# A change to a kernel

A Trainium2 kernel in raw Bass. Each change is traced through the code before it is run; then its result is given, and at the end why.

## The kernel

This version passes the check below. Parts that the changes do not touch are left out, as marked.

~~~python
from contextlib import ExitStack
import concourse.bass as bass
from concourse import mybir
F32 = mybir.dt.float32
F32R = mybir.dt.float32r
F16 = mybir.dt.float16
BF16 = mybir.dt.bfloat16
ALU = mybir.AluOpType
ACT = mybir.ActivationFunctionType
AX_X = mybir.AxisListType.X
P = 128
EPS = 1e-6
QUANT_EPS = 1e-5
ROUND = 12582912.0
def build(nc, x, cond, w, out):
    B, S, D = x.shape
    C = cond.shape[1]
    F = w["gate_w"].shape[0]
    H = 16
    DH = D // H
    SCALE = (H / D) ** 0.5
    KD = D // P
    KF = F // P
    TT = S // P
    HT = P // DH
    NPART = 3
    KROWS = 6 * DH
    VW = 2 * DH
    Q_PARTS = (0, 1, 2, 0, 1, 0)
    K_PARTS = (0, 0, 0, 1, 1, 2)
    NCH = 2 * KF
    HALF = S // 2
    STEPS = 2 * H
    Z_SQ0, Z_XN0, Z_SQ1, Z_XN1 = 1, 2, (22, 23, 24, 25), 26
    T_XT1, T_H1, T_HH1, T_HL1 = 3, 4, 5, 5
    T_QK, T_V = (7, 8, 10, 11), (12, 13)
    T_MAX = 18
# ... lines 38 to 45 stand in the diff
    T_DOWN = [t + 2 for t in T_GH]
# ... lines 47 to 59 stand in the diff
    Z_REST = 22
    W_TURN = {T_XT1: (0, 3), T_QK[1]: (3, 8), T_QK[2]: (8, 9)}
    W_HI = {T_HH1: (0, 3), T_QK[1] + 2: (3, 8), T_QK[3] + 1: (8, 9)}
    W_LO = {T_HH1: (0, 3), T_QK[1] + 2: (3, 8), T_QK[3] + 2: (8, 9)}
    for n in range(4):
        W_TURN[T_MAX + n] = W_HI[T_MAX + n] = W_LO[T_MAX + n] = (9 + n, 10 + n)
    with ExitStack() as ctx:
        def sb(name, shape, dt=F32):
            return ctx.enter_context(nc.sbuf_tensor(name, shape, dt))
        def ps(name, shape, dt=F32):
            return ctx.enter_context(nc.psum_tensor(name, shape, dt))
        def sem(name):
            return ctx.enter_context(nc.semaphore(name))
        parts_d = nc.dram_tensor("parts_d", (B, 2, NPART, D, S), BF16).ap()
# ... lines 74 to 80 stand in the diff
        wdown = sb("wdown", [P, KF, D], BF16)
        ident = sb("ident", [P, P], F32)
        ident_bf = sb("ident_bf", [P, P], BF16)
        ones = sb("ones", [P, P], F32)
        half_pow = sb("half_pow", [P, TT], F32)
        condr = sb("condr", [B, C])
        condT = sb("condT", [C, B])
        p32 = sb("p32", [P, NP_BUF, 2 * S])
        p32_flat = p32[:, :, :].rearrange("p n t -> p (n t)")
        table = sb("table", [P, NSC * KD, B])
        cur = sb("cur", [P, 2, NSC * KD])
# ... lines 92 to 96 left out
        xr = sb("xr", [P, TT, D])
        x1 = sb("x1", [P, TT, D])
        al = sb("al", [P, 3 * D])
        arow = al[0:B, :]
        obrow = xr[0:B, 0, :]
        xn = sb("xn", [P, TT, D])
        stat = sb("stat", [P, 2, 3, TT])
        h32 = sb("h32", [P, KD, S])
        hp_at = nc.sbuf_base
        hp = [sb(f"hp{i}", [P, KD, S], F32R) for i in range(2)]
        hs = [sb(f"hs{i}", [P, KD, S], F32R) for i in range(2)]
# ... lines 108 to 115 stand in the diff
        negmax = sb("negmax", [P, H, TT])
        shift32 = sb("shift32", [GROUP * TT, P])
        shift3 = sb("shift3", [GROUP * TT, NPART, P], BF16)
        oraw = sb("oraw", [P, S])
        orec = sb("orec", [P, TT, GROUP])
        o = sb("o", [P, TT, D])
        oT = hs
        th = sb("th", [P, 2, HALF])
        ug = sb("ug", [P, 2, HALF])
        xt = [t[:, :, :].rearrange("p n t -> p (n t)") for t in (th, ug)]
        xn_flat = xn[:, :, :].rearrange("p t d -> p (t d)")
        rest = xt + [xn_flat[:, 0:S], xn_flat[:, S:2 * S]]
        a32 = sb("a32", [P, 2, HALF])
        a2 = [sb(f"a2{i}", [P, 2, HALF], F32R) for i in range(2)]
        v1_flat = v1[:, :, :, :].rearrange("p t h w -> p (t h w)")
        n_cw = len(KINDS) * KD * C
        cw = v1_flat[:, 0:n_cw].rearrange("p (n k c) -> p n k c", n=len(KINDS), k=KD)
        raw_o = v1_flat[:, n_cw:n_cw + KD * D].rearrange("p (n i) -> p n i", i=D)
        a32_flat = a32[:, :, :].rearrange("p n t -> p (n t)")
        x1_flat = x1[:, :, :].rearrange("p t d -> p (t d)")
# ... lines 136 to 142 stand in the diff
        raw_up = [v0_flat.rearrange("p (n i) -> p n i", i=D), raw_hp[:, :].rearrange("p (n i) -> p n i", i=D)]
        raw_down = raw_hp[:, 0:KD * F]
        tern = xn_flat.bitcast(BF16)[:, 0:KD * F]
# ... lines 146 to 152 stand in the diff
        qi = [v0_flat.bitcast(BF16)[:, F * n:F * (n + 1)] for n in range(2)]
        qT = [v0_flat.bitcast(BF16)[:, F * (2 + n):F * (3 + n)] for n in range(2)]
        qs = sb("qs", [P, TT, 4])
        stage_q = qst[:, :, :].rearrange("p h t -> p (h t)").bitcast(F32)
        raw_qkv = stage_q[:, 0:3 * KD * D].rearrange("p (n i) -> p n i", i=D)
        raw_gh = p32_flat[:, 0:2 * KF * D].rearrange("p (n i) -> p n i", i=D)
        raw_out = p32_flat[:, 2 * KF * D:2 * KF * D + KD * F].rearrange("p (n i) -> p n i", i=F)
        core = ps("core", [P, 4, 512])
        smb = [core[:, n, :] for n in range(2)]
        stb = [core[:, 2 + n, :] for n in range(2)]
        core_flat = core[:, :, :].rearrange("p a b -> p (a b)")
# ... lines 164 to 170 left out
        wbank = gen + [pvb]
        first_bank = [smb[0], pvb, smb[1], stb[0], stb[1], smb[0], pvb, smb[1], stb[0], pvb, gen[1], gen[0], gen[2]]
        up_bank = smb
        tern_bank = [smb[n].bitcast(BF16) for n in range(2)]
        def two_banks(b, pair):
            return (0, 2) if b == B - 1 else pair
        def gh_bank(b, n):
            return gen[0] if b == B - 1 else gen[n % 2]
        qkv_bank = [smb[1], stb[0], stb[1]]
        names = """past raw_gate_load raw_hidden_load raw_out_load raw_up0_load raw_up1_load raw_down_load raw_qkv_load raw_o_load cond_load cond2_load ob_load ident_set consts_set cond_t cond_tc cw_t cw_tc cw2_t cw2_tc
# ... lines 181 to 187 stand in the diff
        gh_mm tanh_ u_ a_ ah a_lo y_mm yt x2_ x2_st
        wsum wsum_mm wq_ tern tern_t_ tern_c up_t up_hi up_lo
        x2_ld0 x2_ld1 x2_ld2 x2_ld3 xr_ld0 xr_ld1 xr_ld2 xr_ld3 out_st0 out_st1 out_st2 out_st3
# ... lines 191 to 201 stand in the diff
            if not isinstance(b, int):
                eng.sem_inc(s["past"], 1)
        def run_pipeline(eng, iteration):
            for i in range(-1, B + 1):
                iteration(i, i >= 1, 0 <= i < B, i + 1 < B)
        def ahead(i, z, z_first, z_later):
            b = 0 if (i, z) == (-1, z_first) else i + 2 if z == z_later else B
            return [b] if b < B else []
        def timeline(i, prev, here, prep):
            there = (prep, here, prev)
            def at(z, t):
                return [i + 1 - t // STEPS] if t % STEPS == z and there[t // STEPS] else []
            def stream(z, t0):
                third = next(n for n in range(3) if t0 <= z + n * STEPS < t0 + STEPS)
                return [(i + 1 - third, z + third * STEPS - t0)] if there[third] else []
            return at, stream
# ... lines 218 to 220 left out
        HALVES = [1] * (STEPS - Z_TILES) + [2 if Z_WHOLE[0] <= z < Z_WHOLE[1] else 1 for z in range(STEPS)]
# ... lines 222 to 227 left out
        def run_between(i, z, first_half, second_half):
            n = z - Z_TILES if i == B - 1 else z + STEPS - Z_TILES if i == B else -1
# ... lines 230 to 240 left out
                     [t[:, :, :].rearrange("p k n -> p (k n)")[:, 512 * g:512 * g + 512] for t in dst])
                    for g in range(len(tiles) // 4)]
        def cols(raw):
            return lambda r, k: raw[:, r, k * P:(k + 1) * P]
        WG_QKV = groups(cols(raw_qkv), 3 * KD, KD, wqkv)
        WG = (groups(cols(raw_o), KD, KD, wo)
              + groups(cols(raw_gh), 2 * KF, KD, wgh)
              + groups(cols(raw_out), KD, KF, wout))
        assert len(first_bank) == len(WG)
        WG_UP = groups(lambda r, k: raw_up[r // KF][:, r % KF, k * P:(k + 1) * P], 2 * KF, KD, wup)
# ... lines 251 to 268 stand in the diff
                need(sp, name, per, b, k)
                past(sp, b)
            sp.dma_start(condr[:, :], cond).then_inc(s["cond_load"], 16)
            for i, n in enumerate(KINDS[:NFIRST]):
                sp.dma_start(cw[:, i, :, :], w[n].rearrange("(k p) c -> p k c", p=P)).then_inc(s["cond_load"], 16)
            sp.wait_ge(s["xa_load"], 16)
            sp.dma_start(raw_o, w["W_o"].rearrange("(r p) i -> p r i", p=P)).then_inc(s["raw_o_load"], 16)
            for i, n in enumerate(("gate", "hidden")):
                sp.dma_start(raw_gh[:, KF * i:KF * i + KF, :], w[f"{n}_w"].rearrange("(r p) i -> p r i", p=P)).then_inc(s[f"raw_{n}_load"], 16)
            sp.dma_start(raw_out, w["out_w"].rearrange("(r p) i -> p r i", p=P)).then_inc(s["raw_out_load"], 16)
# ... lines 279 to 292 stand in the diff
                sp.wait_ge(s["qk_m"], 1)
                first_part(sp, 0, 1, "first_qm")
                sp.wait_ge(s["qkv_t"], len(WG_QKV))
                sp.wait_ge(s["first_qh"], 16)
                first_rows(sp, qst, 0, Q_PARTS, 0)
                sp.wait_ge(s["qk_l"], 1)
                first_part(sp, 0, 2, "parts0_st")
                sp.wait_ge(s["qk_l"], 2)
                first_part(sp, 1, 2, "parts1_st")
                sp.wait_ge(s["first_qm"], 16)
                first_rows(sp, qst, 0, Q_PARTS, 1)
                sp.wait_ge(s["parts0_st"], 16)
# ... lines 305 to 321 stand in the diff
                sp.dma_start(parts_d[bass.ds(b, 1), j % 2, :, (j // 2) * P:(j // 2 + 1) * P, :].rearrange("o n p t -> p (o n) t"),
                             qk3[:, j % 2, :, :]).then_inc(s[f"parts{j % 2}_st"], 16)
            def load_xa(b):
                need_sp("sq1", TT, b, 0)
                need_sp("xn1", TT, b, 0)
                sp.dma_start(xa[:, :, :], rows_of(x, b)).then_inc(s["xa_load"], 16)
            def load_xr(b):
                need_sp("x1_", 2, b, 0)
                if b == 0:
                    sp.wait_ge(s["row_ob"], 1)
                sp.dma_start(xr[:, :, :], rows_of(x, b)).then_inc(s["xr_load"], 16)
            def store_x2(b):
                need_sp("x2_", 2, b, 2)
                sp.dma_start(rows_of(x2_d, b), x1[:, :, :]).then_inc(s["x2_st"], 16)
            def iteration(i, prev, here, prep):
                last, nxt = i - 1, i + 1
                if i == B - 1:
                    sp.wait_ge(s["v_mm"], TT // 2 * B)
                    sp.dma_start(raw_down.rearrange("p (r i) -> p r i", i=F), w["down_w"].rearrange("(r p) i -> p r i", p=P)).then_inc(s["raw_down_load"], 16)
                if not isinstance(i, int) or i >= 2:
                    store_x2(i - 2)
                if prev:
                    need_sp("yt", 2, last, 0)
                    need_sp("x1b", 1, last, 0)
                    if last == 0:
                        sp.wait_ge(s["alpha_stored"], 16)
                    sp.dma_start(al[:, :], alpha_d[bass.ds(last, 1), :].broadcast_to([P, 3 * D])).then_inc(s["al_load"], 16)
                if here:
                    shift(i, 1)
# ... lines 351 to 356 stand in the diff
                if i == -1:
                    first_stack()
                if here:
                    shift(i, 2)
                if prep:
                    if i != -1:
                        stack(nxt, 0)
                    store_parts(nxt, 2)
                    store_parts(nxt, 3)
# ... lines 366 to 378 stand in the diff
                        if n == 1:
                            sp.wait_ge(s["tern"], 1)
                        sp.dma_start(raw_up[n], w["up_w"][n * F:(n + 1) * F, :].rearrange("(r p) i -> p r i", p=P)).then_inc(s[f"raw_up{n}_load"], 16)
                    sp.wait_ge(s["xn1"], TT * B)
                    for b, t in [(0, t) for t in range(TT)]:
                        load_tile(b, t)
                for z in range(STEPS):
                    run_between(i, z, first_half, second_half)
                if prev and not here:
                    store_x2(last)
            def load_tile(b, t):
                if t == 0:
                    sp.wait_ge(s["x2_st"], 16 * (b + 1))
                need_sp("xn3", TT, b, t + 1 - TT)
                sp.dma_start(xa[:, t, :], tile_of(x2_d, b, t)).then_inc(s[f"x2_ld{t}"], 16)
            def tile_of(t, b, n):
                return t[bass.ds(b, 1), n * P:(n + 1) * P, :].rearrange("o p d -> p (o d)")
            def first_half(at):
# ... lines 397 to 399 left out
                for b, t in at(L_DOWN):
                    need_sp("final", TT, b, t + 1)
                    sp.dma_start(tile_of(out, b, t), x1_b[:, t, :]).then_inc(s[f"out_st{t}"], 16)
            def second_half(at):
                for b, t in at(0):
                    if b == 0 and t == 0:
                        sp.wait_ge(s["pv_mm"], NG * KT * B)
                    need_sp("final", TT, b, t + 1 - TT)
# ... lines 408 to 413 left out
        def _(pool):
# ... lines 415 to 422 left out
            pool.memset(v0[:, :, :, DH:VW], 1.0).then_inc(s["consts_set"], 1)
            pool.wait_ge(s["consts_set"], 3)
            def rstd(b, i):
                need(pool, f"sq{i}", TT, b, TT)
                past(pool, b)
                st = stat[:, i % 2]
                pool.tensor_scalar(st[:, 1, :], st[:, 0, :], 1.0 / D, EPS, ALU.mult, ALU.add).then_inc(s[f"ms{i}"], 1)
                need(pool, f"ms{i}", 1, b, 1)
                pool.tensor_tensor(st[:, 2, :], st[:, 1, :], half_pow[:, :], ALU.pow).then_inc(s[f"rs{i}"], 1)
# ... lines 432 to 435 left out
            def qk_parts(b, j):
                need(pool, "qk_m", 2 * KD, b, j + 1)
                if b == 0 and j >= 2:
                    pool.wait_ge(s[f"parts{j % 2}_st"], 16)
                pool.tensor_tensor(qk3[:, j % 2, 2, :], rest[j], qk3[:, j % 2, 1, :], ALU.subtract).then_inc(s["qk_l"], 1)
# ... lines 441 to 444 left out
            def second_residual(b, c):
                need(pool, "x1b", 1, b, 1)
                need(pool, "yt", 2, b, c + 1)
# ... lines 448 to 456 left out
            def iteration(i, *there):
                at, stream = timeline(i, *there)
                for z in range(STEPS):
                    for b in at(z, T_SQ2):
                        rstd(b, 2)
                    for n, t in enumerate(T_GH):
# ... lines 463 to 474 left out
                    for j, t in enumerate(T_QK):
                        for b in at(z, t + 2):
                            qk_parts(b, j)
                    if isinstance(i, int) and i == -1 and z == T_V[1] + 3:
                        pool.wait_ge(s["qk_l"], 2 * KD)
                        pool.memset(kst[KROWS:KROWS + NPART, :, :], 1.0).then_inc(s["kones"], 1)
                        pool.wait_ge(s["kones"], 1)
                    if i == -1 and z == Z_REST + 2:
                        pool.wait_ge(s["cw2_t"], 1)
                        pool.wait_ge(s["wt_t"], 1)
                        pool.memset(v1[:, :, :, DH:VW], 1.0).then_inc(s["v1_ones"], 1)
# ... lines 486 to 490 left out
                    for n, t in enumerate(T_GH):
# ... lines 492 to 523 left out
        def _(act):
# ... lines 525 to 529 left out
            for i, n in enumerate(("W_q", "W_k", "W_v")):
                act.dma_start(raw_qkv[:, KD * i:KD * i + KD, :], w[n].rearrange("(r p) i -> p r i", p=P)).then_inc(s["raw_qkv_load"], 16)
            def other_tables():
                act.wait_ge(s["cw2_t"], 1)
                act.copy(x1_flat[0:C, 0:(NSC - NFIRST) * D], core_flat[0:C, 2 * S:2 * S + (NSC - NFIRST) * D]).then_inc(s["cw2_tc"], 1)
# ... lines 535 to 546 left out
            def exp(b, m):
                for k in range(2):
                    need(act, "st_mm", 2 * STEPS, b, 2 * m + k + 1)
                    if k == 0:
                        need(act, "pv_mm", NG * KT, b, (m - NP_BUF) // 2 + 1)
                    act.activation(p32[:, ring(b, m), k * S:(k + 1) * S], stb[k], ACT.Exp, scale=SCALE).then_inc(s["exp_"], 1)
            def o_out(b, g):
                need(act, "pv_mm", NG * KT, b, KT * (g + 1))
                need(act, "o_tr", NG, b, g)
                act.copy(oraw[:, :], pvb[:, :]).then_inc(s["o_raw"], 1)
            def tanh(b, n):
                need(act, "gh_mm", NCH, b, n + 1)
                if n == 0:
                    need(act, "qk_l", 2 * KD, b + 2, 2)
# ... lines 561 to 566 left out
            def qk_high(b, j):
                need(act, "qk_mm", 2 * KD, b, j + 1)
                if b == 0 and j >= 2:
                    act.wait_ge(s[("first_qh", "first_kh")[j % 2]], 16)
                else:
                    need(act, f"parts{j % 2}_st", 16 * KD, b, 16 * (j // 2))
                act.copy(qk3[:, j % 2, 0, :], gen[QK_BANK[j]][:, :]).then_inc(s["qk_h"], 1)
                if (b, j) == (0, 1):
                    act.wait_ge(s["qk_h"], 2)
                    first_part(act, 1, 0, "first_kh")
            def v_high(b, j):
                need(act, "v_mm", TT // 2, b, j + 1)
                need(act, "pv_mm", NG * KT, b - 1, 0)
                if (b, j) == (1, 0):
                    act.wait_ge(s["v1_ones"], 1)
                act.copy(vbuf[b % 2][:, 2 * j:2 * j + 2, :, 0:DH], gen[V_BANK[j]][:, :].rearrange("p (t h d) -> p t h d", t=2, h=H)).then_inc(s["v_h"], 1)
            def qk_middle(b, j):
                need(act, "qk_r", 2 * KD, b, j + 1)
                if b == 0 and j >= 2:
                    act.wait_ge(s[("first_qm", "first_km")[j % 2]], 16)
                    act.wait_ge(s["qk_l"], j - 1)
                act.copy(qk3[:, j % 2, 1, :], rest[j]).then_inc(s["qk_m"], 1)
                if (b, j) == (0, 1):
                    act.wait_ge(s["qk_m"], 2)
# ... lines 591 to 596 left out
            def iteration(i, *there):
                at, stream = timeline(i, *there)
                for z in range(STEPS):
                    for b, m in stream(z, T_PV + 1):
                        if m % (2 * KT) == 2 * KT - 1:
                            o_out(b, m // (2 * KT))
                    for b in at(z, T_XN2 + 1):
                        xnorm_rest(b)
                    for j, t in enumerate(T_QK):
                        for b in at(z, t + 1):
                            qk_high(b, j)
                    for j, t in enumerate(T_V):
                        for b in at(z, t + 1):
                            v_high(b, j)
                    for n, t in enumerate(T_GH):
# ... lines 612 to 614 left out
                    for b, m in stream(z, T_ST):
                        exp(b, m)
                    for j, t in enumerate(T_QK):
                        for b in at(z, t + 2):
                            qk_middle(b, j)
                    for b in at(z, T_OT + 1):
# ... lines 621 to 623 left out
                    for b in at(z, T_HH1):
                        need(act, "v_mm", TT // 2, b, 0)
# ... lines 626 to 630 left out
                    if i == -1 and z == T_QK[1] + 2:
                        act.wait_ge(s["first_kh"], 16)
                        first_rows(act, kst, 1, K_PARTS, 0)
                        act.wait_ge(s["first_km"], 16)
                        first_rows(act, kst, 1, K_PARTS, 1)
# ... lines 636 to 643 left out
                    for n, t in enumerate(T_GH):
# ... lines 645 to 647 left out
                    for t in range(TT):
                        for b in ahead(i, z, Z_SQ0, Z_SQ1[t]):
                            need(act, "xa_load", 16, b, 16)
                            need(act, "qk_l", 2 * KD, b, 0)
                            need(act, "xt2", KD, b - 3, KD)
                            squares(b, 1, xa, t, t + 1)
                    for n, t in enumerate(T_GH):
# ... lines 655 to 658 left out
                    for n, zu in enumerate(Z_UP):
                        if (i, z) == (B - 1, zu):
                            split_up(n)
                    run_between(i, z, first_half, second_half)
            def split_up(n):
                act.wait_ge(s["up_t"], n + 1)
                act.copy(WG_UP[UP_ORDER[n]][1][0], up_bank[n % 2]).then_inc(s["up_hi"], 1)
            def first_half(at):
                for b, t in at(L_HH3):
                    if b == 0 and t == 0:
                        act.wait_ge(s["up_t"], len(WG_UP))
                    need(act, "h32_3", KD * TT, b, KD * (t + 1))
                    need(act, "v2_mm", 2 * TT, b, 2 * (t + 1 - TT))
                    a = slice(t * P, (t + 1) * P)
# ... lines 673 to 680 stand in the diff
                for b, t in at(0):
                    gelu(b, t, 0)
            def second_half(at):
                for b, t in at(0):
                    gelu(b, t, 1)
            def gelu(b, t, c):
                if (b, t, c) == (0, 0, 0):
                    act.wait_ge(s["pv_mm"], NG * KT * B)
                need(act, "g_mm", 2 * TT, b, 2 * t + c + 1)
                need(act, "hmul", 2 * TT, b, 2 * t + c - 1)
# ... lines 691 to 694 left out
        def _(dve):
# ... lines 696 to 734 left out
            def maxima(b, n):
                need(dve, "smax_mm", 2 * STEPS, b, n + 1)
                dve.tensor_reduce(negmax[:, n // TT, n % TT:n % TT + 1], smb[n % 2], AX_X, ALU.max, negate=True).then_inc(s["smax"], 1)
            def shift_parts(b, g):
                turned = smb[0][0:GROUP * TT, 0:P]
                need(dve, "shift_t", NG, b, g + 1)
                need(dve, "shift_st", 16 * NG, b, 16 * g)
                dve.tensor_copy(shift3[:, 0, :], turned).then_inc(s["shift_c"], 1)
                need(dve, "shift_c", 4 * NG, b, 4 * g + 1)
                dve.tensor_tensor(shift32[:, :], turned, shift3[:, 0, :], ALU.subtract).then_inc(s["shift_c"], 1)
                need(dve, "shift_c", 4 * NG, b, 4 * g + 2)
                dve.tensor_copy(shift3[:, 1, :], shift32[:, :]).then_inc(s["shift_c"], 1)
                need(dve, "shift_c", 4 * NG, b, 4 * g + 3)
                dve.tensor_tensor(shift3[:, 2, :], shift32[:, :], shift3[:, 1, :], ALU.subtract).then_inc(s["shift_c"], 1)
            def heads_out(b, g):
                need(dve, "o_tr", NG, b, g + 1)
                need(dve, "o_norm", NG, b, g)
                pv = pvb[:, :].rearrange("p (q h w) -> p q h w", q=TT, w=VW)
                dve.reciprocal(orec[:, :, :].unsqueeze(3), pv[:, :, :, DH:DH + 1]).then_inc(s["o_rec"], 1)
                need(dve, "o_rec", NG, b, g + 1)
                if g == 0:
                    need(dve, "o_t", KD, b, 0)
                dve.tensor_tensor(o[:, :, g * GROUP * DH:(g + 1) * GROUP * DH].rearrange("p q (h d) -> p q h d", d=DH), pv[:, :, :, 0:DH],
                                  orec[:, :, :].unsqueeze(3).broadcast_to([P, TT, GROUP, DH]), ALU.mult).then_inc(s["o_norm"], 1)
            def qk_rest(b, j):
                need(dve, "qk_h", 2 * KD, b, j + 1)
                dve.tensor_tensor(rest[j], gen[QK_BANK[j]][:, :], qk3[:, j % 2, 0, :], ALU.subtract).then_inc(s["qk_r"], 1)
# ... lines 762 to 765 left out
            def first_residual(b, c):
                if c == 0:
# ... lines 768 to 770 left out
                    need(dve, "qk_l", 2 * KD, b + 1, 2 * KD)
# ... lines 772 to 783 left out
            def second_scaling(b, c):
                need(dve, "y_mm", NCH, b, KF * (c + 1))
                scaled("yt", h32[:, c, :], gen[Y_BANK], D)
            def ternary_weights(step):
# ... lines 788 to 790 left out
                if step == 2:
                    dve.wait_ge(s["wsum_mm"], 1)
                    dve.tensor_scalar(wmean[:, :], smb[1][:, 0:1], 1.0 / (D * F), QUANT_EPS, ALU.mult, ALU.max).then_inc(s["wq_"], 1)
# ... lines 794 to 800 left out
                if step == 4:
                    dve.wait_ge(s["wq_"], 4)
                    dve.wait_ge(s["xt2"], KD * (B - 1))
                    dve.wait_ge(s["qk_l"], 2 * KD * B)
# ... lines 805 to 809 left out
            def split_up(n):
                hi, lo = WG_UP[UP_ORDER[n]][1]
                dve.wait_ge(s["up_hi"], n + 1)
                dve.tensor_tensor(lo, up_bank[n % 2], hi.bitcast(F32), ALU.subtract).then_inc(s["up_lo"], 1)
            def iteration(i, *there):
                at, stream = timeline(i, *there)
                for z in range(STEPS):
                    for b in at(z, T_DOWN[KF - 1] + 1):
                        second_scaling(b, 0)
                    for b, m in stream(z, T_PV + 2):
                        if m % (2 * KT) == 2 * KT - 1:
                            heads_out(b, m // (2 * KT))
                    for g, t in enumerate(T_TURN):
                        for b in at(z, t):
                            shift_parts(b, g)
                    for b, m in stream(z, T_MAX):
                        maxima(b, 2 * m)
                    for n, t in enumerate(T_GH):
# ... lines 828 to 830 left out
                    for b, m in stream(z, T_MAX):
# ... lines 832 to 836 left out
                    for b in ahead(i, z, Z_XN0, Z_XN1):
                        if b == 0:
                            dve.wait_ge(s["tab_copy"], 1)
                            dve.tensor_copy(cur[:, 0, 0:nf].unsqueeze(2), table[:, 0:nf, bass.ds(b, 1)]).then_inc(s["cur_set"], 1)
                        else:
                            if b == 1:
                                dve.wait_ge(s["tab2_copy"], 2)
                            dve.tensor_copy(cur[:, 0, :].unsqueeze(2), table[:, :, bass.ds(b, 1)]).then_inc(s["cur_set"], 1)
# ... lines 845 to 862 left out
                    for b in at(z, T_OT + 1):
                        o_low(b)
                    for j, t in enumerate(T_QK):
                        for b in at(z, t + 1):
                            qk_rest(b, j)
                    for b in at(z, T_XN2):
                        xnorm(b, 2, x1, TT // 2)
                        dve.tensor_copy(cur[:, 1, :].unsqueeze(2), table[:, :, bass.ds(b, 1)]).then_inc(s["cur2_set"], 1)
# ... lines 871 to 874 left out
                    for n, t in enumerate(T_GH):
# ... lines 876 to 878 left out
                    for n, zu in enumerate(Z_UP):
# ... lines 880 to 882 left out
            def norm_b(b, t):
                if t == 0:
                    need(dve, "h32_3", KD * TT, b, 0)
                    dve.tensor_copy(cur[:, 0, :].unsqueeze(2), table[:, :, bass.ds(b, 1)]).then_inc(s["cur_set"], 1)
                need(dve, "rs3", TT, b, t + 1)
                dve.tensor_scalar(xn_b[:, t, :], xa[:, t, :], stat[:, 1, 2, t:t + 1], None, ALU.mult).then_inc(s["xn3"], 1)
            def scale_b(b, t):
                if b == 0 and t == 0:
                    for n in range(2):
                        dve.wait_ge(s[f"parts{n}_st"], 16 * KD * B)
# ... lines 893 to 898 left out
            def h_mul(b, t, c):
                need(dve, "gelu", 2 * TT, b, 2 * t + c + 1)
                need(dve, "v2_mm", 2 * TT, b, 2 * t + c + 1)
                dve.tensor_tensor(hb[t % 2][:, c * S:(c + 1) * S], stb[c], ge[:, c, :], ALU.mult).then_inc(s["hmul"], 1)
# ... lines 903 to 943 left out
        def _(pe):
            def exact(out_, terms, start=True, stop=True, **kw):
                passes = [(l[a], r[c]) for l, r in terms for a, c in ((0, 0), (0, 1), (1, 0))]
                for i, (l, r) in enumerate(passes):
# ... lines 948 to 956 left out
            def transpose_weights(gs, t_sem, lo_sem, banks, g0=0, g1=None):
                for g in range(g0, len(gs) if g1 is None else g1):
                    if g >= len(banks):
                        pe.wait_ge(s[lo_sem], g + 1 - len(banks))
                    for i, a in enumerate(gs[g][0]):
# ... lines 962 to 972 left out
            def other_tables(step):
                rest_t, rows_t = core_flat[0:C, 2 * S:4 * S], pvb[0:C, :]
# ... lines 975 to 991 left out
            def other_weights(g0, g1):
                for g in range(g0, g1):
# ... lines 994 to 999 left out
                    if g == 9:
                        pe.wait_ge(s["raw_out_load"], 16)
                        pe.wait_ge(s["qk_r"], 2 * KD)
                        pe.wait_ge(s["v_h"], TT // 2)
# ... lines 1004 to 1007 left out
                        pe.wait_ge(s["wt_lo"], g - first_bank[0:g][::-1].index(bank))
                    for i, a in enumerate(WG[g][0]):
                        last = pe.transpose(bank[:, i * P:(i + 1) * P], a, ident[:, :])
                    last.then_inc(s["wt_t"], 1)
            def norm_t(b, i):
                need(pe, f"xn{i}", TT, b, TT)
                for k in range(KD):
                    for t in range(TT):
                        last = pe.transpose(gen[XT_BANK[k]][:, t * P:(t + 1) * P], xn[:, t, k * P:(k + 1) * P], ident[:, :])
                    last.then_inc(s[f"xt{i}"], 1)
# ... lines 1018 to 1030 stand in the diff
                pe.transpose(smb[0][0:GROUP * TT, 0:P], negmax[:, g * GROUP:(g + 1) * GROUP, :].rearrange("p h t -> p (h t)"), ident[:, :]).then_inc(s["shift_t"], 1)
            def scores(b, m):
                g, kt, pair = m // (2 * KT), m % (2 * KT) // 2, m % 2
# ... lines 1034 to 1040 stand in the diff
            def weighted(b, m):
                g, kt = m // (2 * KT), m % (2 * KT) // 2
                if kt == 0 and g == 0:
                    need(pe, "v_h", TT // 2, b, TT // 2)
                if kt == 0:
                    need(pe, "o_norm", NG, b, g)
                need(pe, "exp_", 2 * STEPS, b, 2 * m + 2)
                for j in range(GROUP):
                    last = pe.matmul(pvb[j * VW:(j + 1) * VW, :], vbuf[b % 2][:, kt, GROUP * g + j, :],
                                     p32[:, ring(b, m - 1 + j // 2), (j % 2) * S:(j % 2 + 1) * S], start=(kt == 0), stop=(kt == KT - 1))
                last.then_inc(s["pv_mm"], 1)
            def turn_group(b, g):
                need(pe, "o_raw", NG, b, g + 1)
# ... lines 1054 to 1056 left out
            def project_qk(b, j):
# ... lines 1058 to 1061 left out
                for name, per, other, k in ((), (("xt_", 2, b - 2, 1),), (("qk_r", 2 * KD, b, 2),), (("h32_2", KD, b - 2, 1), ("xt_", 2, b - 2, 2)))[j]:
                    need(pe, name, per, other, k)
                col0 = ((j % 2) * KD + j // 2) * P
                exact(gen[QK_BANK[j]][:, :], [(col(wqkv, k, col0, P), col(hp, k, 0, S)) for k in range(KD)]).then_inc(s["qk_mm"], 1)
            def project_v(b, j):
                if j == 0:
                    need(pe, "h32_2", KD, b - 2, 2)
                need(pe, "qk_r", 2 * KD, b, (1, 2 * KD)[j])
                for t in range(2):
                    last = exact(gen[V_BANK[j]][:, t * D:(t + 1) * D],
                                 [(col(hp, k, (2 * j + t) * P, P), col(wqkv, k, 2 * D, D)) for k in range(KD)])
                last.then_inc(s["v_mm"], 1)
            def turn_o(b):
                need(pe, "o_norm", NG, b, NG)
                need(pe, "a_", NCH, b, 0)
                need(pe, "v_h", TT // 2, b + 1, TT // 2)
                for k in range(KD):
                    for t in range(TT):
                        last = pe.transpose(gen[two_banks(b, OT_BANK)[k]][:, t * P:(t + 1) * P], o[:, t, k * P:(k + 1) * P], ident[:, :])
                    last.then_inc(s["o_t"], 1)
            def project_o(b, c):
                if c == 0:
                    need(pe, "ol", KD, b, KD)
                if c == 1:
                    need(pe, "yt", 2, b, 0)
                    need(pe, "h32_1", KD, b + 2, 1)
                for t in range(2):
                    last = exact(gen[two_banks(b, OP_BANK)[c]][:, t * D:(t + 1) * D],
                                 [(col(oT, k, (2 * c + t) * P, P), col(wo, k, 0, D)) for k in range(KD)])
                last.then_inc(s["oproj"], 1)
            def gate_hidden(b, n):
                c, j = n // KF, n % KF
                if n == 0:
                    need(pe, "hl2", KD, b, KD)
                    need(pe, "v_h", TT // 2, b + 2, 1)
                need(pe, "a_", NCH, b, n if b == B - 1 else n - 1)
                for k2 in range(2):
                    last = exact(gh_bank(b, n)[:, k2 * HALF:(k2 + 1) * HALF],
                                 [(col(wgh, k, k2 * F + j * P, P), col(hs, k, c * HALF, HALF)) for k in range(KD)])
                last.then_inc(s["gh_mm"], 1)
            def swiglu_down(b, n):
                c, j = n // KF, n % KF
                if n == 0:
                    need(pe, "v_h", TT // 2, b + 2, 2)
                if n == KF:
                    need(pe, "yt", 2, b, 1)
# ... lines 1108 to 1114 left out
            def ternary_weights(step):
                if step == 1:
                    pe.wait_ge(s["smax"], 2 * STEPS * B)
                    pe.wait_ge(s["wsum"], 1)
                    pe.matmul(smb[1][:, 0:1], ones[:, :], wabs[:, :], start=True, stop=True).then_inc(s["wsum_mm"], 1)
                if step >= 5:
# ... lines 1121 to 1123 left out
                    for j in range(KF // 2):
                        for r in range(KD):
                            a = r * F + (n * KF // 2 + j) * P
                            last = pe.transpose(tern_bank[n][:, (j * KD + r) * P:(j * KD + r + 1) * P], tern[:, a:a + P], ident_bf[:, :])
                    last.then_inc(s["tern_t_"], 1)
            def turn_up(n):
                if n == 0:
                    pe.wait_ge(s["raw_up0_load"], 16)
                    pe.wait_ge(s["shift_c"], 4 * NG * B)
# ... lines 1133 to 1140 left out
                for c, a in enumerate(WG_UP[UP_ORDER[n]][0]):
                    last = pe.transpose(up_bank[n % 2][:, c * P:(c + 1) * P], a, ident[:, :])
                last.then_inc(s["up_t"], 1)
            def iteration(i, *there):
                at, stream = timeline(i, *there)
                for z in range(STEPS):
                    turned = [(b, g) for g, t in enumerate(T_TURN) for b in at(z, t)]
                    for b, g in turned:
                        shift_turn(b, g)
                    if not turned:
                        for b, m in stream(z, T_MAX):
                            scores_max(b, 2 * m)
                    for b, m in stream(z, T_ST):
# ... lines 1154 to 1169 stand in the diff
                        pe.wait_ge(s["wt_lo"], len(WG))
                    for b in at(z, T_XT1):
                        need(pe, "v_h", TT // 2, b, 0)
                        need(pe, "yt", 2, b - 3, 2)
                        need(pe, "ol", KD, b - 2, 1)
                        norm_t(b, 1)
                        if b == 0:
                            transpose_weights(WG_QKV, "qkv_t", "qkv_lo", qkv_bank, 1, 3)
                    for c in range(2):
                        for b in at(z, T_OP[c]):
                            project_o(b, c)
                    for j, t in enumerate(T_QK):
                        for b in at(z, t):
                            project_qk(b, j)
                    for b in at(z, T_XT2):
                        need(pe, "qk_r", 2 * KD, b + 2, 1)
                        norm_t(b, 2)
                    for j, t in enumerate(T_V):
# ... lines 1188 to 1193 left out
                    for n, t in enumerate(T_GH):
                        for b in at(z, t):
                            gate_hidden(b, n)
                    for n, t in enumerate(T_DOWN):
                        for b in at(z, t):
                            swiglu_down(b, n)
                    for b, m in stream(z, T_PV + 1):
                        if m % (2 * KT) == 2 * KT - 1:
                            turn_group(b, m // (2 * KT))
                    if i == B - 1 and z in Z_TERN:
                        ternary_weights(Z_TERN.index(z))
                    for n, zu in enumerate(Z_UP):
# ... lines 1206 to 1208 left out
            def norm_t_b(b, t):
# ... lines 1210 to 1212 left out
                for k in range(KD):
                    last = pe.transpose(xt_bank[:, k * P:(k + 1) * P], xn_b[:, t, k * P:(k + 1) * P], ident[:, :])
                last.then_inc(s["xt3"], 1)
            def unit(b, t, c):
                if c == 0:
                    if b == 0 and t == 0:
                        pe.wait_ge(s["up_lo"], len(WG_UP))
                        pe.wait_ge(s["exp_"], 2 * STEPS * B)
                    need(pe, "hl3", TT, b, t + 1)
                for bank, first, sem_, free in ((smb[c], F, "g_mm", "gelu"), (stb[c], 0, "v2_mm", "hmul")):
                    need(pe, free, 2 * TT, b, 2 * t + c - 1)
                    exact(bank, [(col(hp, k, t * P, P), col(wup, k, first + c * S, S)) for k in range(KD)]).then_inc(s[sem_], 1)
            def q_transpose(b, t):
                if b == 0 and t == 0:
                    pe.wait_ge(s["o_norm"], NG * B)
# ... lines 1228 to 1272 left out
~~~

## The check

Each version is built for the chip and then run in the instruction-level simulator with its race detector on. The run must end, and the outputs must be finite and agree with the reference within bounds. A version can fail by a data race, a semaphore race, a deadlock, NaN or inf, wrong values, a read of memory that it has not written, or a refusal by the build. The simulator fills memory that was never written with NaN and refuses most reads of bytes that still belong to an earlier tile.

## Change 1, to the kernel above

~~~diff
--- before.py
+++ after.py
@@ -38,8 +38,8 @@
     GROUP = 4
     T_TURN = [T_MAX + 2 * GROUP * (g + 1) for g in range(H // GROUP)]
     T_ST = T_MAX + 11
-    T_PV = T_ST + 2
-    T_OT = T_PV + STEPS + 2
+    T_PV = T_ST + 1
+    T_OT = T_PV + STEPS + 3
     T_OP = (T_OT + 3, T_OT + 4)
     T_SQ2, T_XN2, T_XT2, T_H2, T_HH2, T_HL2 = [T_OT + n for n in (6, 7, 8, 9, 10, 10)]
     T_GH = [T_OT + 13 + n - (n > 5) for n in range(NCH)]
@@ -47,13 +47,14 @@
     T_BIAS = T_OT + 17
     Z_TERN = (18, 19, 20, 21, 22, 24, 25)
     Z_UP = (20, 21, 22, 23, 26, 27, 29, 29)
-    UP_ORDER = (0, 1, 4, 5, 2, 3, 6, 7)
+    UP_ORDER = (4, 5, 0, 1, 6, 7, 2, 3)
     Z_TILES = 28
     Z_WHOLE = (1, 13)
     assert T_DOWN[-1] + 1 < 3 * STEPS
     KT = S // P
-    NP_BUF = 6
+    NP_BUF = 2 * KT
     NG = H // GROUP
+    N_PLACES = 3
     KINDS = ("attn_gamma_w", "attn_beta_w", "ffn_gamma_w", "ffn_beta_w", "norm_w", "attn_alpha_w", "ffn_alpha_w")
     NSC = 5
     NFIRST = 2
@@ -74,7 +75,6 @@
         shift_d = nc.dram_tensor("shift_d", (B, NPART, H * TT, P), BF16).ap()
         alpha_d = nc.dram_tensor("alpha_d", (B, 3 * D), F32).ap()
         x2_d = nc.dram_tensor("x2_d", (B, S, D), F32).ap()
-        wqkv = [sb(f"wqkv{i}", [P, KD, 3 * D], F32R) for i in range(2)]
         wo = [sb(f"wo{i}", [P, KD, D], F32R) for i in range(2)]
         wgh = [sb(f"wgh{i}", [P, KD, 2 * F], F32R) for i in range(2)]
         wout = [sb(f"wout{i}", [P, KF, D], F32R) for i in range(2)]
@@ -108,8 +108,9 @@
         qk3 = sb("qk3", [P, 2, NPART, S], BF16)
         v0 = sb("v0", [P, TT, H, VW])
         stack_at = nc.sbuf_base
-        qst = sb("qst", [P, H, S], BF16)
-        kst = sb("kst", [P, H, S], BF16)
+        wqkv = [sb(f"wqkv{i}", [P, KD, 3 * D], F32R) for i in range(2)]
+        qst = sb("qst", [P, N_PLACES * GROUP, S], BF16)
+        kst = sb("kst", [P, N_PLACES * GROUP, S], BF16)
         v1 = sb("v1", [P, TT, H, VW])
         vbuf = (v0, v1)
         assert B % 2 == 0
@@ -136,7 +137,7 @@
         cwT_first = a32_flat[0:C, 0:NFIRST * D].rearrange("c (n d) -> c n d", d=D)
         cwT_rest = x1_flat[0:C, 0:(NSC - NFIRST) * D].rearrange("c (n d) -> c n d", d=D)
         cwT_rows = oraw[0:C, 0:2 * D]
-        wup = [nc.alloc_sbuf_tensor_at(f"wup{n}", [P, KD, 2 * F], F32R, offset=stack_at + n * H * S * 2) for n in range(2)]
+        wup = [nc.alloc_sbuf_tensor_at(f"wup{n}", [P, KD, 2 * F], F32R, offset=stack_at + n * KD * 2 * F * 4) for n in range(2)]
         raw_hp = nc.alloc_sbuf_tensor_at("raw_hp", [P, 2 * KD * S], F32, offset=hp_at)
         v0_flat = v0[:, :, :, :].rearrange("p t h w -> p (t h w)")
         v1_all = v1[:, :, :, :].rearrange("p t h w -> p (t h w)")
@@ -146,7 +147,7 @@
         tiles_p32 = [p32[:, n, :] for n in range(NP_BUF)]
         ge = tiles_p32[0].rearrange("p (c t) -> p c t", c=2)
         hb, q32 = tiles_p32[1:3], tiles_p32[3:5]
-        xn_b = tiles_p32[5].rearrange("p (t d) -> p t d", d=D)
+        xn_b = kst[:, 2 * GROUP:3 * GROUP, :].rearrange("p h t -> p (h t)").bitcast(F32).rearrange("p (t d) -> p t d", d=D)
         xr_b = v1_all[:, 0:TT * D].rearrange("p (t d) -> p t d", d=D)
         x1_b = v1_all[:, TT * D:2 * TT * D].rearrange("p (t d) -> p t d", d=D)
         h32_b = qk3[:, :, :, :].rearrange("p a n t -> p (a n t)")[:, 0:2 * KD * S].bitcast(F32).rearrange("p (k t) -> p k t", k=KD)
@@ -181,7 +182,7 @@
         tab_mm tab_copy tab2_mm tab2_copy stack_first first_qh first_qm first_kh first_km qkv_t qkv_hi qkv_lo row_mm row_copy row_ob alpha_stored kones
         wt_t wt_hi wt_lo cur_set cur2_set
         xa_load xr_load al_load sq1 ms1 rs1 xn1 xt1 h32_1 hh1 hl1
-        qk_mm qk_h qk_r qk_m qk_l v_mm v_h parts0_st parts1_st v1_ones stack0_ld stack1_ld
+        qk_mm qk_h qk_r qk_m qk_l v_mm v_h parts0_st parts1_st v1_ones stack1_ld stack2_ld stack3_ld
         smax_mm smax shift_t shift_c shift_st shift_ld
         st_mm exp_ pv_mm o_raw o_tr o_rec o_norm
         o_t oh ol oproj xt_ x1_ x1b sq2 ms2 rs2 xn2 xt2 h32_2 hh2 hl2
@@ -191,11 +192,14 @@
         sq3 ms3 rs3 xn3 xt3 h32_3 hh3 hl3 g_mm v2_mm gelu hmul amax qscale q32_ qi_ q_t q_tc d_mm final
         """.split()
         s = {n: sem(n) for n in names}
+        STACK = ("stack_first", "stack1_ld", "stack2_ld", "stack3_ld")
         def need(eng, name, per, b, k):
             v = b * per + k
             if isinstance(v, int) and (v <= 0 or b >= B):
                 return
             eng.wait_ge(s[name], v)
+        def place(b, g):
+            return (b * NG + g + 1) % N_PLACES * GROUP
         def ring(b, m):
             return (b * STEPS + m) % NP_BUF
         def past(eng, b):
@@ -251,18 +255,19 @@
         block = ctx.enter_context(nc.Block())
         def rows_of(t, b):
             return t[bass.ds(b, 1), :, :].rearrange("o (t p) d -> p (o t) d", p=P)
-        def stack_part(eng, st, which, parts, b, tile, h0, h1, name):
-            for g, part in enumerate(parts):
-                stack_rows(eng, st, which, g, part, b, tile, h0, h1, name)
-        def stack_rows(eng, st, which, g, part, b, tile, h0, h1, name):
-            eng.dma_start(st[g * DH:(g + 1) * DH, tile * HT + h0:tile * HT + h1, :],
-                          parts_d[bass.ds(b, 1), which, part, tile * P + h0 * DH:tile * P + h1 * DH, :].rearrange("o (h d) t -> d (o h) t", d=DH)).then_inc(s[name], 16)
+        def stack_part(eng, st, which, parts, b, g, name):
+            for n, part in enumerate(parts):
+                stack_rows(eng, st, which, n, part, b, g, name)
+        def stack_rows(eng, st, which, n, part, b, g, name):
+            h0, r0 = place(b, g), g * GROUP * DH
+            eng.dma_start(st[n * DH:(n + 1) * DH, h0:h0 + GROUP, :],
+                          parts_d[bass.ds(b, 1), which, part, r0:r0 + GROUP * DH, :].rearrange("o (h d) t -> d (o h) t", d=DH)).then_inc(s[name], 16)
         def first_part(eng, which, part, name):
             eng.dma_start(parts_d[0, which, part, 0:P, :], qk3[:, which, part, :]).then_inc(s[name], 16)
         def first_rows(eng, st, which, parts, part):
             for g, p in enumerate(parts):
                 if p == part:
-                    stack_rows(eng, st, which, g, part, 0, 0, 0, GROUP, "stack_first")
+                    stack_rows(eng, st, which, g, part, 0, 0, "stack_first")
         @block.sync
         def _(sp):
             def need_sp(name, per, b, k):
@@ -279,14 +284,17 @@
             for i, n in enumerate(KINDS[NFIRST:]):
                 sp.dma_start(cw[:, NFIRST + i, :, :], w[n].rearrange("(k p) c -> p k c", p=P)).then_inc(s["cond2_load"], 16)
             sp.dma_start(obrow[:, :], w["out_b"].rearrange("(o d) -> o d", o=1).broadcast_to([B, D])).then_inc(s["ob_load"], 16)
-            def stack(b, tile):
+            def place_free(b, g):
+                if g >= N_PLACES:
+                    need_sp("st_mm", 2 * STEPS, b, 4 * GROUP * (g + 1 - N_PLACES))
+                else:
+                    need_sp("st_mm", 2 * STEPS, b - 1, 4 * GROUP * (NG + g + 1 - N_PLACES))
+            def stack(b, g):
                 for n in range(2):
-                    need_sp(f"parts{n}_st", 16 * KD, b, 16 * (tile + 1))
-                pieces = ((0, GROUP, "stack_first"), (GROUP, HT, "stack0_ld")) if tile == 0 else ((0, HT, "stack1_ld"),)
-                for h0, h1, name in pieces:
-                    need_sp("st_mm", 2 * STEPS, b - 1, 4 * (tile * HT + h1))
-                    for st, which, parts in ((qst, 0, Q_PARTS), (kst, 1, K_PARTS)):
-                        stack_part(sp, st, which, parts, b, tile, h0, h1, name)
+                    need_sp(f"parts{n}_st", 16 * KD, b, 16 * (g * GROUP // HT + 1))
+                place_free(b, g)
+                for st, which, parts in ((qst, 0, Q_PARTS), (kst, 1, K_PARTS)):
+                    stack_part(sp, st, which, parts, b, g, STACK[g])
             def first_stack():
                 sp.wait_ge(s["qk_h"], 1)
                 first_part(sp, 0, 0, "first_qh")
@@ -305,17 +313,17 @@
                 first_rows(sp, qst, 0, Q_PARTS, 2)
                 sp.wait_ge(s["parts1_st"], 16)
                 first_rows(sp, kst, 1, K_PARTS, 2)
-                stack_part(sp, qst, 0, Q_PARTS, 0, 0, GROUP, HT, "stack0_ld")
+                stack_part(sp, qst, 0, Q_PARTS, 0, 1, "stack1_ld")
                 for name in ("first_kh", "first_km"):
                     sp.wait_ge(s[name], 16)
-                stack_part(sp, kst, 1, K_PARTS, 0, 0, GROUP, HT, "stack0_ld")
+                stack_part(sp, kst, 1, K_PARTS, 0, 1, "stack1_ld")
             def shift(b, g):
                 n0, n1 = g * GROUP * TT, (g + 1) * GROUP * TT
                 need_sp("shift_c", 4 * NG, b, 4 * (g + 1))
                 sp.dma_start(shift_d[bass.ds(b, 1), :, n0:n1, :].rearrange("o n m t -> m (o n) t"), shift3[:, :, :]).then_inc(s["shift_st"], 16)
                 need_sp("shift_st", 16 * (H // GROUP), b, 16 * (g + 1))
-                need_sp("st_mm", 2 * STEPS, b - 1, 4 * GROUP * (g + 1))
-                sp.dma_start(qst[KROWS:KROWS + NPART, g * GROUP:(g + 1) * GROUP, :],
+                place_free(b, g)
+                sp.dma_start(qst[KROWS:KROWS + NPART, place(b, g):place(b, g) + GROUP, :],
                              shift_d[bass.ds(b, 1), :, n0:n1, :].rearrange("o n (h j) t -> (o n) h (j t)", h=GROUP)).then_inc(s["shift_ld"], 16)
             def store_parts(b, j):
                 need_sp("qk_l", 2 * KD, b, j + 1)
@@ -351,6 +359,8 @@
                     load_xr(i)
                 if i + 2 < B:
                     load_xa(i + 2)
+                if here:
+                    stack(i, 3)
                 if prep and i != -1:
                     store_parts(nxt, 0)
                     store_parts(nxt, 1)
@@ -366,13 +376,15 @@
                 if here:
                     shift(i, 3)
                 if prep:
+                    if i != -1:
+                        stack(nxt, 1)
                     shift(nxt, 0)
                 if i == -1:
-                    stack(0, 1)
+                    stack(0, 2)
                     sp.wait_ge(s["row_ob"], 1)
                     sp.dma_start(alpha_d, arow[:, :]).then_inc(s["alpha_stored"], 16)
                 if here and prep:
-                    stack(nxt, 1)
+                    stack(nxt, 2)
                 if i == B - 1:
                     sp.wait_ge(s["pv_mm"], NG * KT * (B - 1))
                     for n in range(2):
@@ -673,8 +685,7 @@
                     act.copy(hp[0][:, :, a], h32_b[:, :, a]).then_inc(s["hh3"], 1)
                 for b, t in at(L_SQ3):
                     if b == 0 and t == 0:
-                        last = max(m for m in range(STEPS) if ring(B - 1, m) == NP_BUF - 1)
-                        act.wait_ge(s["pv_mm"], NG * KT * (B - 1) + (last | 3) // 2 + 1)
+                        act.wait_ge(s["st_mm"], 2 * STEPS * B)
                     need(act, f"x2_ld{t}", 16, b, 16)
                     need(act, "xt3", TT, b, t + 1 - TT)
                     act.activation(xn_b[:, t, :], xa[:, t, :], ACT.Square, accum_out=stat[:, 1, 0, t:t + 1]).then_inc(s["sq3"], 1)
@@ -1018,13 +1029,13 @@
             def col(pair, k, a, n):
                 return [t[:, k, a:a + n] for t in pair]
             def scores_max(b, n):
-                for first, name in ((0, "stack_first"), (TT * GROUP, "stack0_ld"), (TT * HT, "stack1_ld")):
+                for first, name in ((TT * GROUP * g, STACK[g]) for g in range(NG)):
                     if n == first:
                         need(pe, name, 192, b, 192)
                 if (b, n) == (0, 0):
                     pe.wait_ge(s["wt_lo"], 8)
                 need(pe, "smax", 2 * STEPS, b, n - 1)
-                h, q = n // TT, n % TT
+                h, q = place(b, n // TT // GROUP) + n // TT % GROUP, n % TT
                 pe.matmul(smb[n % 2], qst[0:KROWS, h, q * P:(q + 1) * P], kst[0:KROWS, h, :], start=True, stop=True).then_inc(s["smax_mm"], 1)
             def shift_turn(b, g):
                 need(pe, "smax", 2 * STEPS, b, TT * GROUP * (g + 1))
@@ -1034,7 +1045,7 @@
                 if m % (2 * KT) == 0:
                     need(pe, "shift_ld", 16 * NG, b, 16 * (g + 1))
                 for k in range(2):
-                    h = GROUP * g + 2 * pair + k
+                    h = place(b, g) + 2 * pair + k
                     need(pe, "exp_", 2 * STEPS, b, 2 * m + k - 1)
                     last = pe.matmul(stb[k], kst[0:KROWS + NPART, h, kt * P:(kt + 1) * P], qst[0:KROWS + NPART, h, :], start=True, stop=True)
                     last.then_inc(s["st_mm"], 1)
@@ -1154,16 +1165,16 @@
                         if isinstance(b, int) and b == 0 and m == 0:
                             pe.wait_ge(s["kones"], 1)
                         scores(b, m)
-                    for b, m in stream(z, T_PV):
-                        if m % 4 == 3:
-                            weighted(b, m - 2)
-                            weighted(b, m)
                     for b, g in turned:
                         need(pe, "shift_c", 4 * NG, b, 4 * g + 2)
                         for b2, m in stream(z, T_MAX):
                             scores_max(b2, 2 * m)
                     for b, m in stream(z, T_MAX):
                         scores_max(b, 2 * m + 1)
+                    for b, m in stream(z, T_PV):
+                        if m % (2 * KT) == 2 * KT - 1:
+                            for kt in range(KT):
+                                weighted(b, m - 2 * (KT - 1 - kt))
                     for b in at(z, T_OT):
                         turn_o(b)
                     if i == 0 and z == 0:
~~~

### Trace

1. The diff, hunk by hunk.
 - `T_PV` becomes T_ST+1 and `T_OT = T_PV + STEPS + 3`. This moves PV work on pvb.
 - `UP_ORDER` is permuted, `NP_BUF = 2 * KT`, and `N_PLACES = 3` is new.
 - `wqkv` is allocated after `stack_at`. `qst` and `kst` shrink to 12 heads, and the `wup` offset is rewritten.
 - `xn_b` moves from p32 tile 5 to kst heads 8..11.
 - Semaphores: `stack0_ld` goes, `stack2_ld` and `stack3_ld` come. `STACK` and `place` are new.
 - `stack_part`, `stack_rows`, `first_rows`, `place_free`, `stack` and `shift` work per group. The sync queue gains stack(i,3), stack(nxt,1) and stack(nxt,2).
 - The `L_SQ3` wait becomes `st_mm`.
 - `scores_max` and `scores` index by `place`. `weighted` runs in one batch of four calls per eight m, after `scores_max`.

2. Shapes. The stb, smb and pvb operands give S=512, so TT=KT=4. Two D blocks fill a bank, so D=256, DH=16, KD=2, HT=8, KROWS=96. `len(first_bank)` is 13 and equals 1+KF+KF/2, so KF=8 and F=1024. STEPS=32, NG=4, T_ST=29, T_PV=30. T_OT is 65 both before (31+34) and after, so everything hung on it stays put.

3. Space per partition. qst+kst go from 32768 to 24576 bytes. p32 goes from 6 to 8 tiles of 4096, which is +8192. wqkv only moves, so the net is zero. `KD * 2 * F * 4` is 16384, equal to the old `H * S * 2`. There is one more semaphore.

4. Does the new p32 ring of 8 protect its tiles? exp(b,m) waits for pv_mm at (m-8)//2+1. For m=8 that is 1, and weighted m=1 reads ring slots 0 and 1. For m=10 it is 2, for m=15 it is 4. For m=0 of a later b it is 16b-3, which is group 3's kt=0 of b-1, the reader of slots 0 and 1. m=7 gives 16b. Every slot is freed by its own reader. Startup staging fills 4096+2048 floats, tiles 0 to 5, so tiles 6 and 7 are fresh.

5. Can the grouped PV deadlock? exp(8) sits at step 37 on ScalarE and needs pv_mm 1, which TensorE gives in step 37. Before it TensorE has scores_max(2m), then scores(8), needing exp_ up to 16 (m=7, step 36), then scores_max(2m+1), which needs VectorE's first maximum of that step. Ahead of that maximum VectorE has only second_scaling, heads_out and shift_parts, none needing the current exp. PV steps are z=5, 13, 21, 29 and turns are z=26, 2, 10, 18, so they never share a step. At z=29 exp(b+1,0) needs weighted(b, group 3), issued that step after scores(b+1,0), which needs exp_ of (b,31) only. No cycle appears.

6. pvb order: weighted at 37, o_out and turn_group at 38, heads_out at 39, next group at 45 behind `need(pe, "o_norm", NG, b, g)`. The last heads_out is t=63, before turn_o at 65. The handshakes still cover each pvb reuse.

7. Are the three places recycled safely? Index n=4b+g must wait for n-3. For g=3 `place_free` waits st_mm 16 of the same b, group 0. For g=0, 1, 2 it waits 32, 48, 64 of b-1, groups 1, 2, 3. A group gives 16 st_mm, and its scores follow its scores_max on TensorE, whose matmuls complete in program order by the Trainium skill's tensor engine page. `shift` uses the same test. b=0 yields values ≤0 and skips.

8. Data arriving in the places. Group g needs tile g*4//8, and the parts wait is 16*(g*4//8+1): 16, 16, 32, 32. Each name gets 12 DMAs, 192, matched by `need(pe, name, 192, b, 192)` at n=0, 16, 32, 48. Could another b's increments meet that wait? stack(1,0) waits for st_mm 32 of b=0, after TensorE passed b=0's wait; the others are alike. The ones rows 96..98 are set over all of kst and the stacks write only rows 0..95.

9. Staging: raw_qkv occupies 6144 bytes of qst, heads 0..5, and place(0,0) is head 4. `sp.wait_ge(s["qkv_t"], len(WG_QKV))` comes before every qst stack write on that queue, so the transposes have read it.

10. Sync queue order. stack(i,3) stands behind load_xr(i), whose x1_ of i-1 comes around z=5 or 6, and is needed at z=10. stack(nxt,0) waits for z=12 and is needed at z=18. shift(i,3) comes from z=18 and serves z=21. stack(nxt,1) waits for z=20 and is needed at z=26. shift(nxt,0) at z=26 serves z=29. stack(nxt,2) waits for z=28 and is needed at z=2. Each wait precedes its use.

11. wup over live memory. From stack_at: wqkv 0..12288, qst 12288..24576, kst 24576..36864; wup[0] 0..16384, wup[1] to 32768. Group u writes 2048 bytes at 2048u in both. At i=B-1, scores m=z+3 are issued before turn_up in the step, so from z=20 only group 3 is unfinished, until z=28. Its place is B%3, and B is not printed.
 - With place 2 (B=2 or 8, B being even), the live bytes are qst 20480..24576, lo groups 2 and 3, and kst 32768.., outside wup. `UP_ORDER` leaves 2 and 3 to z=29, after m=31.
 - With B=4, place 1, lo groups 0 and 1 at z=23, 24 would overwrite qst 16384..20480 while scored.
 The order, the `+ 1` in `place` and the `xn_b` choice all fit place 2. The first half of the order, 4,5,0,1, still reads raw_up[0] only, as g%4<2.

12. wqkv's last readers are project_qk and project_v of B-1 at i=B-2, ahead on TensorE; split_up waits `up_t`. The earlier DMAs into these places were waited for by TensorE.

13. `xn_b` is bytes 32768..36864, 1024 floats, just past wup. Its first writer, the Square, waits st_mm 2*STEPS*B, all scores, given at z=28. ScalarE's exp(31) precedes this wait, and TensorE's z=28 scores need only earlier exps, so it returns.

14. Weighing. The riskiest access is the early wup write over qst and kst, closed by `UP_ORDER` with Z_UP 29 for groups 2 and 3, provided B%3 is 2. The xn_b move is closed by the st_mm wait. The remaining doubt is B and the unprinted lines; the forecast is a clean run.

Verdict before the run: it passes the check (chance of passing: 85 in 100).

### Result

The version failed with a data race.

~~~text
PsumBankConflict: PSUM bank conflict (core 0): PE WRITE(gen2) and the earlier DVE READ(gen2) both use PSUM bank 7, partitions 0-31, and nothing orders them: the earlier instruction is DVE instruction #1121 and engine PE is only synchronized with DVE instructions through #1120.
Prior Instruction I-7574 : DVE TensorTensor wait:S[y_mm]>=112 out=[dt.float32@h32_set+512:[[1024, 128], [1, 512]]] in=[dt.float32@gen2_set:[[512, 128], [1, 512]], dt.float32@al_set+256:[[768, 128], [0, 2], [1, 256]]] op=AluOpType.mult  update:S[yt]++1
Current Instruction I-15068 :  PE Matmult out=[dt.float32@gen2_set:[[512, 128], [1, 128]]] in=[dt.float32@ident_set:[[128, 128], [1, 128]], dt.float32@o_set+128:[[1024, 128], [1, 128]]] start_tensor_calc=True stop_tensor_calc=True is_transpose=True tile_size=(128, 128) tile_position=(0, 0) 
~~~

## Trying a fix

The earlier instruction is `second_scaling`: `y_mm` 112 = 16*6+8*2 and `h32_set+512` give b=6, c=1. The current one, reading `o_set+128`, is the k=1 transpose of `turn_o`, likely of b=7, on gen2. `turn_o` waits for `o_norm`, never for `yt`. That last scaling is likely at `T_DOWN[-1] + 1` = 95, step 63 of b=7. `heads_out` of group 3 stood at step 64, so VectorE order made `o_norm` cover the scaling. `T_PV = T_ST + 1` moves it to 63, likely just ahead of the scaling: VectorE is known through #1120, the read is #1121. A repair must order `turn_o` after b-1's scalings. `project_o` has that wait, but only after the transposes; moving `T_PV` back would undo the change. No other printed wait shows this slip.

~~~diff
--- before.py
+++ after.py
@@ -1085,4 +1085,5 @@
             def turn_o(b):
                 need(pe, "o_norm", NG, b, NG)
+                need(pe, "yt", 2, b, 0)
                 need(pe, "a_", NCH, b, 0)
                 need(pe, "v_h", TT // 2, b + 1, TT // 2)
~~~

For b=7 the wait asks for `yt` 14, which instruction #1121 itself gives, so both gen2 transposes follow the read. That scaling's matmuls stand at step 94 of b-1, well before `turn_o`, and `project_o` waits for the same count four steps later, so a deadlock is unlikely. No space or semaphore is added. What remains is the tail after `turn_o`, where the moved `wup` and `xn_b` are read; B=8 gives place 2, which suits them. Chance of passing: 88 in 100.

The patched version passed the check.

The run bears out the missing `yt` wait; the patched version was not run on a chip. It cures the fault but orders more than it needs: the k=0 transposes wait too, though the last b's go to `gen[0]`. That overlap is given up. "both gen2 transposes" is false: k=1 has four. "would undo the change" is inexact: `T_PV` is one part, but moved back alone, with `T_OT` kept at 65, it would deadlock: at step 38 of b=0 TensorE's `scores` of m=9 would wait for `exp_` 17, whose exp waits for `pv_mm` 1, which TensorE gives only after that `scores`. The step of c=1's scaling was guessed, as its line is left out; that `o_norm` comes before the read follows from the message, since `turn_o` waits for `o_norm` and TensorE is known only through #1120.

## Why change 1 failed

A wait on `o_norm` covers what stands before its increment in VectorE's order, and nothing after it. The other two waits of `turn_o` could not help: `a_` counts chunks that come before the last y matmul, and `need` skips `v_h` when b+1 is B.

A run on a chip could go wrong (not tried): the Trainium skill's PSUM page says such a meeting in one bank and quadrant raises `PSUM_COLLISION`, and that colliding readers mostly get wrong data.

The trace in hindsight. Steps 2 and 6 count their steps rightly but stopped short, so the clean run forecast in step 14 was false. Step 2 closed with "everything hung on it stays put". Step 6 concluded "The handshakes still cover each pvb reuse", looking only at pvb. It was assumed that `o_norm` ordered nothing else.

The hint was in print: for the last b, `project_o` at c=1 writes the same second bank of the pair as `turn_o` at k=1 and has the wait on `yt`, although `turn_o` writes that bank earlier.

Step 5 overstated a wait: `scores_max` of index n asks for `smax` n-1, so 2m+1 needs the maxima 0 to 2m-1, not the first maximum of its own step; that slip is harmless. Step 7's "b=0 yields values ≤0 and skips" holds for groups 0 to 2 only: group 3 of b=0 waits for `st_mm` 16, as it must. Step 11 left B%3 open; the message's b=6 and the last-b bank pair point to B=8 and place 2, as it supposed; `OT_BANK` is not printed.

To carry over. When a change moves an increment earlier in its engine's order, list every buffer and PSUM bank that its waiter then touches, and check which earlier instructions on the incrementing engine the wait covered only by program order.
